# A change to a kernel

A Trainium2 kernel in raw Bass. Each change is traced through the code before it is run; then its result is given, and at the end why.

## The inputs

The reference program's inputs, by name, type and shape:

~~~text
x: float32 [16, 128, 256]
ctx_1024: float32 [16, 128, 256]
L0_attn_in_proj_w: float32 [5, 256, 640]
L0_attn_conv_w: float32 [5, 512, 4]
L0_attn_conv_b: float32 [5, 512]
L0_attn_out_proj_w: float32 [5, 512, 256]
L0_attn_ssm_ln_g: float32 [5, 256]
L0_attn_ssm_ln_b: float32 [5, 256]
L0_attn_wq: float32 [256, 1024]
L0_attn_wk: float32 [256, 1024]
L0_attn_wv: float32 [256, 1024]
L0_attn_wo: float32 [1024, 256]
L0_attn_attn_ln_g: float32 [256]
L0_attn_attn_ln_b: float32 [256]
L0_xattn_W_q: float32 [256, 256]
L0_xattn_b_q: float32 [256]
L0_xattn_W_k: float32 [256, 256]
L0_xattn_b_k: float32 [256]
L0_xattn_W_v: float32 [256, 256]
L0_xattn_b_v: float32 [256]
L0_xattn_W_o: float32 [256, 256]
L0_xattn_b_o: float32 [256]
L0_ffn_router_kernel_DE: float32 [256, 8]
L0_ffn_kernel_gating_EDF: float32 [8, 256, 512]
L0_ffn_kernel_up_EDF: float32 [8, 256, 512]
L0_ffn_kernel_down_EFD: float32 [8, 512, 256]
L1_attn_Wq: float32 [256, 256]
L1_attn_Wk: float32 [256, 256]
L1_attn_Wv: float32 [256, 256]
L1_xattn_inv_scale_factor: float32 [1, 1]
L1_xattn_ln1_w: float32 [256]
L1_xattn_ln1_b: float32 [256]
L1_xattn_ln2_w: float32 [256]
L1_xattn_ln2_b: float32 [256]
L1_xattn_ln3_w: float32 [256]
L1_xattn_ln3_b: float32 [256]
L1_xattn_ln4_w: float32 [256]
L1_xattn_ln4_b: float32 [256]
L1_ffn_rhs: float32 [256, 256]
~~~

## The kernel

This version passes the check below. Parts that the changes do not touch are left out, as marked.

~~~python
from contextlib import ExitStack
import concourse.bass as bass
from concourse import mybir
F32 = mybir.dt.float32
F32R = mybir.dt.float32r
BF16 = mybir.dt.bfloat16
I32 = mybir.dt.int32
U32 = mybir.dt.uint32
ALU = mybir.AluOpType
ACT = mybir.ActivationFunctionType
AX = mybir.AxisListType
P = 128
SEQS = 16
D = 256
# ... lines 15 to 26 left out
HI, LO = 0, 1
def product(pe, out, lhs, rhs, start, stop):
    pe.matmul(out, lhs[HI], rhs[HI], start=start, stop=False)
    pe.matmul(out, lhs[HI], rhs[LO], start=False, stop=False)
    return pe.matmul(out, lhs[LO], rhs[HI], start=False, stop=stop)
def stage_load_and_norm(nc, ctx, io, mem):
    X, ACTV, ACT_T, ident, neghalf = mem["x"], mem["act"], mem["act_t"], mem["ident"], mem["neghalf"]
# ... lines 34 to 46 left out
    with nc.Block() as block:
        @block.sync
        def _(sp):
            for g in range(GROUPS):
                sp.dma_start(X[:, GS * g:GS * g + GS, :],
                             io["x"][GS * g:GS * g + GS].rearrange("b t d -> t b d")).then_inc(x_loaded[g], 16)
# ... lines 53 to 74 left out
        def _(dve):
# ... lines 76 to 80 left out
            def turned_low(g):
                for h in (2 * g, 2 * g + 1):
                    dve.wait_ge(tr_copied, h + 1)
                    tokens = slice(2 * h * P, (2 * h + 2) * P)
                    dve.tensor_tensor(ACT_T[LO][:, :, tokens], psum[6 + h % 2][:, :].rearrange("p (k t) -> p k t", k=KD),
                                      ACT_T[HI][:, :, tokens].bitcast(F32), ALU.subtract).then_inc(tr_low, 1)
# ... lines 87 to 117 left out
        def _(act):
            for h in range(SEQS // 2):
                act.wait_ge(tr_ready, h + 1)
                nc.scalar.activation(ACT_T[HI][:, :, 2 * h * P:(2 * h + 2) * P],
# ... lines 122 to 133 left out
def stage_ssm(nc, ctx, io, mem):
    ACTV, ACT_T, ident, neghalf, psum = mem["act"], mem["act_t"], mem["ident"], mem["neghalf"], mem["psum"]
# ... lines 136 to 138 left out
    sb = lambda name, shape, dt=F32: ctx.enter_context(nc.sbuf_tensor(name, shape, dt))
# ... lines 140 to 162 left out
    y_ready = sem("y_ready")
# ... lines 164 to 169 left out
    z_ready = sem("z_ready")
# ... lines 171 to 184 left out
    with nc.Block() as block:
        @block.sync
        def _(sp):
# ... lines 188 to 197 left out
            sp.dma_start(mem["attn_raw"][:, :, :], io["attn_w_laid"].rearrange("a p n -> p a n")).then_inc(mem["attn_w_loaded"], 16)
            with sp.Fori(0, LAST) as layer:
                reload(layer)
            for tile, name in ((mem["attn_g"], "L0_attn_attn_ln_g"), (mem["attn_b"], "L0_attn_attn_ln_b")):
                sp.dma_start(tile[:, :], io[name].unsqueeze(0).broadcast_to([P, D])).then_inc(mem["attn_ln_loaded"], 16)
        @block.tensor
        def _(pe):
            def project(layer, g, first=False):
# ... lines 206 to 215 left out
                for k in range(KD):
                    mm = product(pe, BC[:, :], [x[:, k, INNER:PROJ] for x in w_in], [x[:, k, tokens] for x in ACT_T],
                                 k == 0, k == KD - 1)
                mm.then_inc(bc_ready, 1)
                for c in range(KI):
# ... lines 221 to 225 left out
                    for k in range(KD):
                        mm = product(pe, XS(c)[:, :], [x[:, k, c * P:(c + 1) * P] for x in w_in],
                                     [x[:, k, tokens] for x in ACT_T], k == 0, k == KD - 1)
# ... lines 229 to 239 left out
            def mix_tokens(layer, g, first=False, last=False):
# ... lines 241 to 251 left out
                for h in range(2):
                    if not (first and g == 0):
                        pe.wait_ge(res_ready, n * 2 - 1 + h)
                    for s in range(2):
                        t = (2 * h + s) * P
                        for c in range(KI):
                            mm = product(pe, UWY[h][:, s * D:(s + 1) * D], [x[:, g % 2, c, t:t + P] for x in (u_hi, u_lo)],
# ... lines 259 to 264 left out
                for h in range(2):
# ... lines 266 to 269 left out
                    mm.then_inc(y_ready, 1)
# ... lines 271 to 285 left out
        def _(act):
# ... lines 287 to 314 left out
            def normalise(layer, g):
                n = layer * GROUPS + g
                act.wait_ge(shift_ready, n + 1)
                for h in range(2):
                    for s in range(2):
                        i = 2 * h + s
                        act.activation(res[:, h, s, :], res[:, h, s, :], ACT.Identity, bias=shift[:, i:i + 1],
                                       scale=rstd[:, i:i + 1]).then_inc(z_ready, 1)
# ... lines 323 to 326 left out
            def copy_turned(layer, g, h):
# ... lines 328 to 331 left out
                act.activation(ACT_T[HI][:, :, t:t + 2 * P], bank, ACT.Copy).then_inc(tr_copied, 1)
# ... lines 333 to 364 left out
        def _(dve):
# ... lines 366 to 385 left out
            def norm(layer, g):
                n = layer * GROUPS + g
                for h in range(2):
                    b = g * GS + 2 * h
                    dve.wait_ge(y_ready, n * 2 + h + 1)
# ... lines 391 to 398 left out
                if not (layer_is(layer, 0) and g == 0):
                    dve.wait_ge(z_ready, n * 4)
# ... lines 401 to 406 left out
            def split_w_out(layer):
                dve.wait_ge(names["w_out_split"], layer * 2 + 1)
                dve.tensor_tensor(w_out[LO][:, :, :], mem["w_out_raw"][:, :, :], w_out[HI][:, :, :].bitcast(F32),
                                  ALU.subtract).then_inc(names["w_out_split"], 1)
            def turned_low(layer, g, h):
# ... lines 412 to 414 left out
                dve.tensor_tensor(ACT_T[LO][:, :, t:t + 2 * P], TR[:, :].rearrange("p (k t) -> p k t", k=KD),
                                  ACT_T[HI][:, :, t:t + 2 * P].bitcast(F32), ALU.subtract).then_inc(tr_low, 1)
# ... lines 417 to 419 left out
            def layer_steps(layer):
                first, last = layer_is(layer, 0), layer_is(layer, LAST)
                for g in range(GROUPS):
# ... lines 423 to 431 left out
                    norm(layer, g)
# ... lines 433 to 440 left out
        def _(pool):
            def invert(layer, g):
# ... lines 443 to 450 left out
            def finish(layer, g, h):
                n = layer * GROUPS + g
                b = g * GS + 2 * h
                pool.wait_ge(z_ready, n * 4 + 2 * h + 2)
# ... lines 455 to 476 left out
            def layer_steps(layer):
                first, last = layer_is(layer, 0), layer_is(layer, LAST)
                for g in range(GROUPS):
# ... lines 480 to 482 left out
                    if before:
                        invert(*before)
# ... lines 485 to 497 left out
            invert(LAST, GROUPS - 1)
# ... lines 499 to 505 left out
HEAD = 64
WIDE = HEADS * HEAD
KW = WIDE // P
OCT = KW // 2
def stage_self_attention(nc, ctx, io, mem):
    X, ACTV, ACT_T, ident, neghalf, psum = mem["x"], mem["act"], mem["act_t"], mem["ident"], mem["neghalf"], mem["psum"]
    sb = lambda name, shape, dt=F32: ctx.enter_context(nc.sbuf_tensor("a_" + name, shape, dt))
    sem = lambda name: mem["sems"]("a_" + name)
    pair = lambda name, shape: (sb(name + "_hi", shape, F32R), sb(name + "_lo", shape, F32R))
    w = mem["attn_w"]
    wq, wk, wv = (chunks_of(w, i, KD) for i in range(3))
    wo = chunks_of(w, 3, KW)
    ln_g, ln_b = mem["attn_g"], mem["attn_b"]
# ... lines 519 to 524 stand in the diff
    zg = sb("zg", [P, D])
    v = sb("v", [P, GS, WIDE])
    q_t = sb("q_t", [P, KW, GT])
    k_t = sb("k_t", [P, KW, GT])
    stats, mv, ve = mem["stats"], mem["mv"], mem["ve"]
    job_ready = sem("job_ready")
    job_act, job_dve = sem("job_act"), sem("job_dve")
    s_ready, masked = sem("s_ready"), sem("masked")
    max_ready, exp_ready = sem("max_ready"), sem("exp_ready")
    inv_ready, prob_ready = sem("inv_ready"), sem("prob_ready")
    pt_ready = sem("pt_ready")
    pt_act, pt_dve = sem("pt_act"), sem("pt_dve")
    ot_ready = sem("ot_ready")
    ot_hi, ot_lo = sem("ot_hi"), sem("ot_lo")
    y_ready, y_added = sem("y_ready"), sem("y_added")
    stats_ready, aggr_ready, var_ready, rstd_ready = (sem(n) for n in (
        "stats_ready", "aggr_ready", "var_ready", "rstd_ready"))
    z_ready, zg_ready, shifted, x_ready = sem("z_ready"), sem("zg_ready"), sem("shifted"), sem("x_ready")
    HALF_TICKS = 2 * GS
    HALVES = 2 * GROUPS
    TICKS = HALVES * HALF_TICKS
    JOBS = 2 * OCT + GS
    JOB_TICKS = (0, 0, 1, 1, 2, 2, 3, 3, 4, 5, 6, 7)
    INVERT, NORM, TURN, MEAN, SPLIT, OUT, INVERT_OUT, NORM_OUT = 1, 2, 3, 5, 7, 8, 9, 10
    LAST_TICK = TICKS - 2 + NORM_OUT
    S, JOB, PT = psum[0:2], psum[2:4], psum[4:6]
    OT = lambda U: psum[6 + U % 2][:, :]
    Y = lambda U: psum[6 + U % 2][:, 0:D]
    def place(m):
        half, i = divmod(m, HALF_TICKS)
        return half // 2, half % 2, i // 2, i % 2
# ... lines 556 to 561 stand in the diff
    def tensor(pe, following):
        def job(half, j):
            n = half * JOBS + j
            G, octet = divmod(half, 2)
            if n >= 2:
                pe.wait_ge((job_act, job_dve)[j % 2], n // 2)
            bank = JOB[j % 2]
            if j < 2 * OCT:
                weights, c = (wq, wk)[j % 2], octet * OCT + j // 2
                for k in range(KD):
                    mm = product(pe, bank[:, :], [x[:, k, c * P:(c + 1) * P] for x in weights], [x[:, k, G * GT:(G + 1) * GT] for x in ACT_T],
                                 k == 0, k == KD - 1)
            else:
                t = G * GT + (j - 2 * OCT) * P
                for k in range(KD):
                    mm = product(pe, bank[:, :], [x[:, k, t:t + P] for x in ACT_T],
                                 [x[:, k, octet * BANK:(octet + 1) * BANK] for x in wv], k == 0, k == KD - 1)
            mm.then_inc(job_ready, 1)
# ... lines 580 to 582 left out
        for m in range(LAST_TICK + 1):
            if m < TICKS and m % 2 == 0:
                G, octet, s, _ = place(m)
                if m % HALF_TICKS == 0:
                    jobs = (m // HALF_TICKS) * (JOBS // 2) + OCT
                    pe.wait_ge(job_act, jobs)
                    pe.wait_ge(job_dve, jobs)
                if m >= 2:
                    pe.wait_ge(masked, m)
                for i in range(4):
                    for par in range(2):
                        rows = slice(par * HEAD, (par + 1) * HEAD)
                        mm = pe.matmul(S[par][:, i * P:(i + 1) * P], q_t[rows, OCT * octet + i, s * P:(s + 1) * P],
                                       k_t[rows, OCT * octet + i, s * P:(s + 1) * P], start=True, stop=True,
# ... lines 597 to 600 left out
            if 0 <= t < TICKS:
# ... lines 602 to 608 left out
            if 0 <= t < TICKS and t % 2 == 1:
                G, octet, s, _ = place(t)
                U = t // 2
                if t % HALF_TICKS == 1:
                    jobs = (t // HALF_TICKS + 1) * (JOBS // 2)
                    pe.wait_ge(job_act, jobs)
                    pe.wait_ge(job_dve, jobs)
                if U >= 2:
                    pe.wait_ge(y_added, U - 1)
                pe.wait_ge(pt_dve, U + 1)
                pe.wait_ge(pt_act, U + 1)
                for i in range(4):
                    for par in range(2):
                        head = octet * 8 + 2 * i + par
                        mm = pe.matmul(OT(U)[par * HEAD:(par + 1) * HEAD, i * P:(i + 1) * P],
                                       v[:, s, head * HEAD:(head + 1) * HEAD], prob_t[:, (t - 1 + par) % 4, i, :],
                                       start=True, stop=True, tile_position=(0, par * HEAD))
                mm.then_inc(ot_ready, 1)
            unit = behind(m, OUT)
            if unit:
                U, G, octet, s = unit
# ... lines 630 to 636 stand in the diff
                job(half, j)
            following(pe, m)
    def scalar(act, following):
        def job(half, j):
            G, octet = divmod(half, 2)
            act.wait_ge(job_ready, half * JOBS + j + 1)
            if j < 2 * OCT:
                act.activation(q_t[:, octet * OCT + j // 2, :], JOB[0][:, :], ACT.Copy, scale=HEAD ** -0.5).then_inc(job_act, 1)
            else:
                act.activation(v[:, j - 2 * OCT, octet * BANK:(octet + 1) * BANK], JOB[0][:, :], ACT.Copy).then_inc(job_act, 1)
        for j in range(0, JOBS, 2):
            job(0, j)
        for m in range(LAST_TICK + 1):
            if m < TICKS:
                act.wait_ge(max_ready, m + 1)
                for i in range(4):
                    e = act.activation(prob[:, m % 4, i, :], prob[:, m % 4, i, :], ACT.Exp,
                                       bias=neg_max[:, m % 4, i:i + 1], accum_out=total[:, m % 4, i:i + 1])
                e.then_inc(exp_ready, 1)
            t = m - TURN
            if 0 <= t < TICKS and t % 2 == 1:
# ... lines 658 to 664 stand in the diff
                if U > 1:
                    act.wait_ge(y_ready, U - 1)
                act.activation(o_t_hi[:, U % 2, :, :], OT(U).rearrange("p (i k) -> p i k", i=OCT), ACT.Copy).then_inc(ot_hi, 1)
            for half, j in jobs_at(m):
                if j % 2 == 0:
                    job(half, j)
            following(act, m)
    def vector(dve, following):
        def job(half, j):
            G, octet = divmod(half, 2)
            dve.wait_ge(job_ready, half * JOBS + j + 1)
            out = k_t[:, octet * OCT + j // 2, :] if j < 2 * OCT else v[:, j - 2 * OCT, octet * BANK:(octet + 1) * BANK]
            dve.tensor_copy(out, JOB[1][:, :]).then_inc(job_dve, 1)
        def measure(b):
# ... lines 679 to 686 left out
        for m in range(LAST_TICK + 1):
            if m < TICKS:
                dve.wait_ge(s_ready, m + 1)
                if m >= 4:
                    dve.wait_ge(pt_ready, m - 3)
                dve.tensor_tensor(prob[:, m % 4, :, :], S[m % 2][:, :].rearrange("p (i k) -> p i k", i=4),
                                  mem["causal"][:, :].unsqueeze(1).broadcast_to([P, 4, P]), ALU.add).then_inc(masked, 1)
                dve.wait_ge(masked, m + 1)
                dve.tensor_reduce(neg_max[:, m % 4, :], prob[:, m % 4, :, :], AX.X, ALU.max,
                                  negate=True).then_inc(max_ready, 1)
            t = m - INVERT
            if 0 <= t < TICKS:
                dve.wait_ge(exp_ready, t + 1)
                dve.reciprocal(inv[:, t % 4, :], total[:, t % 4, :]).then_inc(inv_ready, 1)
            t = m - TURN
# ... lines 702 to 720 stand in the diff
                    dve.wait_ge(y_added, U + 1)
                    measure(b)
            unit = behind(m, NORM_OUT)
            if unit and unit[2]:
                U, G, octet, s = unit
                b = G * GS + s
                i = b % 2
                dve.wait_ge(rstd_ready, b + 1)
                dve.tensor_scalar(z[:, i, :], res[:, i, :], mv[:, i, 0:1], ve[:, i:i + 1],
                                  ALU.subtract, ALU.mult).then_inc(z_ready, 1)
            for half, j in jobs_at(m):
                if j % 2 == 1:
                    job(half, j)
            following(dve, m)
    def gpsimd(pool, following):
        def finish(b):
            pool.wait_ge(z_ready, b + 1)
# ... lines 738 to 746 left out
        for m in range(LAST_TICK + 1):
            t = m - NORM
            if 0 <= t < TICKS:
# ... lines 750 to 752 left out
            unit = behind(m, INVERT_OUT)
            if unit and unit[2]:
                b = unit[1] * GS + unit[3]
# ... lines 756 to 759 left out
            unit = behind(m, NORM_OUT)
            if unit and unit[2]:
                finish(unit[1] * GS + unit[3])
            following(pool, m)
    return {"tensor": tensor, "scalar": scalar, "vector": vector, "gpsimd": gpsimd, "jobs": HALVES * JOBS, "job_ready": job_ready, "masked": masked,
# ... lines 765 to 775 left out
ACT_T_COLS = 2 * KD * SEQS * P
LOW_COLS = SEQS * D + ACT_T_COLS
# ... lines 778 to 781 left out
PAIR = 2
# ... lines 783 to 785 left out
BY_PAIR = {
    "project_k": 1291, "project_v": 1427, "copy_v": 1123, "measure": 0, "invert": 1016, "norm": 1292, "turn_z": 1578,
    "copy_z": 1232, "project_q": 1855, "copy_q": 1585, "add_bias": 2700, "measure_next": 3280, "invert_next": 3874,
    "copy_k": 1010, "norm_next": 3627, "turn_next": 4085, "copy_next": 3815, "logits": 4297, "copy_logits": 3943,
    "copy_k_odd": 1048}
BY_SEQ = {
    "scores": (2088,), "maxima": (1750, 1886, 2072, 1906), "exps": (2038, 2087, 2196, 2101),
    "turn_probs": (2405, 2496, 2757, 2721), "invert_sums": (2008, 2067, 2198, 2117), "outputs": (2920,),
    "share_out": (2436, 2536, 2823, 2701), "project_o": (2967,), "add": (2682,), "copy_probs": (2263, 2260, 2499, 2360),
    "copy_out": (2597,)}
DVE_COPIES = (2,)
KEPT = (("next_z", [P, 2, D], F32), ("next_t", [P, KD, 2 * P], F32), ("router", [P, KD * EXPERTS], F32),
        ("logit", [P, SEQS, EXPERTS], F32), ("iota", [P, SEQS, EXPERTS], F32), ("nought", [P, D], F32), ("ones", [P, P], F32),
        ("either", [P, SEQS + 1, EXPERTS], BF16), ("earlier", [P, P], BF16), ("ones_bf", [P, P], BF16),
        ("before_e", [P, EXPERTS, EXPERTS], F32), ("fills", [P, SEQS], F32), ("lane", [P, P], BF16), ("lane_no", [P, 1], F32),
        ("spare", [P, 1], F32), ("tile_start", [P, SLOT_TILES + 1], F32), ("seq_no", [P, CHOICES * SEQS], F32))
# ... lines 802 to 811 stand in the diff
    places = []
    for phase in phases:
        if phase in BY_SEQ:
            places += [(at + BEAT * b, b, r, phase) for r, at in enumerate(BY_SEQ[phase]) for b in range(SEQS)]
        elif phase in BY_PAIR:
            skipped = EARLY if phase in EARLY_TICKS else 0
            places += [(BY_PAIR[phase] + 2 * BEAT * G, G, 0, phase) for G in range(skipped, PAIRS)]
    return [(phase, n, r) for at, n, r, phase in sorted(places) if first <= at < last]
def stage_cross_attention(nc, low, high, io, mem, attention, cross_handles):
    X, ident, neghalf, psum = mem["x"], mem["ident"], mem["neghalf"], mem["psum"]
    sb = lambda part, name, shape, dt=F32: part.enter_context(nc.sbuf_tensor("x_" + name, shape, dt))
    sem = lambda name: mem["sems"]("x_" + name)
    sem2 = mem["used_again"]
    w = sb(low, "w", [P, 3, KD * D])
    context = sb(low, "context", [P, 2, KD, PT])
    bv = sb(low, "bv", [P, D])
    columns = sb(low, "columns", [P, 8, KD])
    bq, bk, bq_scaled, bk_odd, sel = (columns[:, i, :] for i in range(5))
    neg_max, total, inv = (sb(low, name, [P, 2, TILES, 4]) for name in ("neg_max", "total", "inv"))
    mv, rstd = sb(low, "mv", [P, SEQS, 2]), sb(low, "rstd", [P, SEQS])
    sb(low, "rest", [P, D - 8 * KD - 3 * 8 * TILES - 3 * SEQS])
    w_o = sb(low, "w_o", [P, KD * D])
    sb(low, "rest_2", [P, 2 * D])
    z = sb(low, "z", [P, PAIR, D])
    z_t = sb(low, "z_t", [P, KD, PT])
# ... lines 837 to 845 stand in the diff
        kept[name] = sb(high, "kept_" + name, shape, dt)
    sb(high, "rest_4", [P, REST - KEPT_COLS])
    prob, prob_t = sb(high, "prob", [P, 2, TILES, 4, P]), sb(high, "prob_t", [P, 2, TILES, 4, P])
    w_loaded = [sem(f"w{i}_loaded") for i in range(4)]
    ctx_loaded = [sem(f"ctx_loaded{i}") for i in range(2)]
    bias_loaded, bv_loaded, bo_loaded = sem("bias_loaded"), sem("bv_loaded"), sem("bo_loaded")
    k_even, bk_odd_ready = sem("k_even"), sem("bk_odd_ready")
    bq_ready, sel_ready, v_cleared = sem("bq_ready"), sem("sel_ready"), sem("v_cleared")
    measured, var_ready, rstd_ready = sem("measured"), sem("var_ready"), sem("rstd_ready")
    centred, z_ready, xb_ready = sem("centred"), sem("z_ready"), sem("xb_ready")
    tr_ready, zt_copied = sem("tr_ready"), sem("zt_copied")
    q_ready, k_ready, v_ready = sem("q_ready"), sem("k_ready"), sem("v_ready")
    q_copied, k_copied, v_copied = sem("q_copied"), sem("k_copied"), sem("v_copied")
# ... lines 859 to 863 left out
    y_ready, y_added = sem("y_ready"), sem("y_added")
# ... lines 865 to 870 left out
    S, PT_BANK = psum[0:4], psum[4:6]
    job_bank = lambda n: psum[2] if n < EARLY else psum[6]
    OT, Y = psum[7][:, 0:D], psum[7][:, D:2 * D]
# ... lines 874 to 878 left out
    def sync(sp):
# ... lines 880 to 882 left out
            sp.dma_start(mem["x_rows"][G * PT:(G + 1) * PT].rearrange("(b t) d -> t b d", t=P),
                         X[:, G * PAIR:(G + 1) * PAIR, :]).then_inc(x_stored, 16)
        load = lambda i, name: sp.dma_start(w[:, i, :], io["L0_xattn_" + name + "_laid"]).then_inc(w_loaded[i], 16)
        def load_context(G):
            sp.dma_start(context[:, G % 2, :, :], io["ctx_t_laid"][:, :, G * PT:(G + 1) * PT]).then_inc(ctx_loaded[G % 2], 16)
        sp.dma_start(X[:, :, :], io["x"].rearrange("b t d -> t b d")).then_inc(mem["attn_ln_loaded"], 16)
        sp.wait_ge(attention["y_added"], 3 * SEQS // 2)
        load(0, "W_k")
        load_context(0)
        for tile, name in ((bq, "b_q"), (bk, "b_k")):
            sp.dma_start(tile[:, :], io["L0_xattn_" + name + "_laid"]).then_inc(bias_loaded, 16)
        load(1, "W_v")
        sp.dma_start(bv[:, :], io["L0_xattn_b_v"].unsqueeze(0).broadcast_to([P, D])).then_inc(bv_loaded, 16)
# ... lines 896 to 901 stand in the diff
                store_rows(G - BEHIND - 2)
            sp.wait_ge(v_ready, G - 1)
            load_context(G)
            if G == 3:
                sp.wait_ge(attention["x_ready"], SEQS)
                sp.dma_start(w_o[:, :], io["L0_xattn_W_o_laid"]).then_inc(w_loaded[3], 16)
                sp.dma_start(router[:, :], io["router_laid"]).then_inc(router_loaded, 16)
            if G >= 3:
                mem["load_expert"](sp, G - 3)
        for e in range(PAIRS - 3, EXPERTS):
            mem["load_expert"](sp, e)
        sp.wait_ge(nought_ready, 1)
        sp.dma_start(mem["z_rows"][SEQS * P:SEQS * P + P], kept["nought"][:, :]).then_inc(spares_stored, 16)
# ... lines 915 to 919 left out
    def gpsimd(pool, steps):
# ... lines 921 to 935 left out
                pool.affine_select(out=kept["earlier"][:, :], in_=kept["earlier"][:, :], compare_op=ALU.is_ge, fill=0.0, base=-1,
                                   pattern=[[1, P]], channel_multiplier=-1).then_inc(consts, 1)
                pool.affine_select(out=kept["before_e"][:, :, :], in_=kept["before_e"][:, :, :], compare_op=ALU.is_ge, fill=0.0,
                                   base=-1, pattern=[[1, EXPERTS], [-1, EXPERTS]], channel_multiplier=0).then_inc(consts, 1)
            elif n == 4:
                numbers(kept["fills"][:, :], [[P, SEQS]]).then_inc(consts, 1)
                numbers(kept["lane"][:, :], [[1, P]]).then_inc(consts, 1)
                numbers(kept["tile_start"][:, :], [[P, SLOT_TILES + 1]]).then_inc(consts, 1)
            elif n == 5:
                numbers(kept["seq_no"][:, :], [[0, CHOICES], [1, SEQS]]).then_inc(consts, 1)
                numbers(kept["lane_no"][:, :], [[0, 1]], 1).then_inc(consts, 1)
                numbers(kept["spare"][:, :], [[0, 1]], 1, SEQS * P).then_inc(consts, 1)
# ... lines 948 to 958 stand in the diff
                    for handle in attention["handles"]:
                        pool.sem_clear(handle)
            elif phase == "norm":
                if n > 0:
                    pool.wait_ge(tr_ready, n)
                pool.tensor_tensor(z[:, :, :], X[:, at, :], wide(mv[:, at, 0]), ALU.subtract).then_inc(centred, 1)
                pool.wait_ge(centred, n + 1)
                pool.wait_ge(rstd_ready, n + 1)
                pool.tensor_tensor(z[:, :, :], z[:, :, :], wide(rstd[:, at]), ALU.mult).then_inc(z_ready, 1)
            elif phase == "share_out":
                pool.wait_ge(inv_ready[r], n + 1)
                pool.tensor_tensor(prob[:, n % 2, r, :, :], prob[:, n % 2, r, :, :],
                                   inv[:, n % 2, r, :].unsqueeze(2).broadcast_to([P, 4, P]), ALU.mult).then_inc(prob_ready[r], 1)
            elif phase == "add_bias":
# ... lines 973 to 977 left out
            elif phase == "invert_next":
# ... lines 979 to 981 left out
    def vector(dve, steps):
        def measure(n, stats, mv, ve, stepped, var_ready):
# ... lines 984 to 992 left out
        for phase, n, r in steps:
            if phase == "selections":
# ... lines 995 to 999 left out
            elif phase == "measure":
                dve.wait_ge(attention["x_ready"], (n + 1) * PAIR)
                measure(n, stats, mv, rstd, measured, var_ready)
            elif phase == "copy_k":
# ... lines 1004 to 1011 left out
                if n == 0:
                    dve.wait_ge(bq_ready, 1)
                dve.wait_ge(q_ready, n + 1)
                if n >= 2:
                    dve.wait_ge(s_ready[TILES - 1], (n - 1) * PAIR)
                for k in range(KD):
                    qc = dve.tensor_scalar(q_t[:, n % 2, k, :], job_bank(n)[:, k * PT:(k + 1) * PT], XHEAD ** -0.5, bq_scaled[:, k:k + 1],
                                           ALU.mult, ALU.add)
                qc.then_inc(q_copied, 1)
            elif phase == "copy_probs" and r in DVE_COPIES:
                copy_probs(dve.tensor_copy, dve, n, r)
            elif phase == "copy_v":
                dve.wait_ge(v_ready, n + 1)
# ... lines 1025 to 1031 stand in the diff
                    heads_of = lambda x: x.rearrange("p s (h a d) -> p s h a d", a=2, d=XHEAD)[:, :, :, par, :]
                    vc = dve.tensor_tensor(heads_of(v[:, n % 2, par, :, :]),
                                           heads_of(job_bank(n)[:, :].rearrange("p (s d) -> p s d", s=PAIR)),
                                           heads_of(bv[:, :].unsqueeze(1).broadcast_to([P, PAIR, D])), ALU.add)
                vc.then_inc(v_copied, 1)
            elif phase == "norm_next":
                dve.wait_ge(mem["e_rstd_ready"], n + 1)
                if n >= 1:
                    dve.wait_ge(next_turned, n)
                    dve.wait_ge(z_stored, 16 * n)
                for s in range(PAIR):
                    b = n * PAIR + s
                    zn = dve.tensor_scalar(next_z[:, s, :], X[:, b, :], mem["mv"][:, b, 0:1], mem["ve"][:, b:b + 1],
# ... lines 1045 to 1061 left out
            elif phase == "copy_out":
                dve.wait_ge(ot_ready, n + 1)
                dve.tensor_copy(o[:, :, :], OT.rearrange("p (k t) -> p k t", k=KD)).then_inc(o_ready, 1)
            elif phase == "add":
                dve.wait_ge(y_ready, n + 1)
                dve.wait_ge(xb_ready, n // PAIR + 1)
                dve.tensor_tensor(X[:, n, :], Y, X[:, n, :], ALU.add).then_inc(y_added, 1)
            elif phase == "measure_next":
                dve.wait_ge(y_added, (n + 1) * PAIR)
                measure(n, mem["stats"], mem["mv"], mem["ve"], mem["e_stats_ready"], mem["e_var_ready"])
    def scalar(act, steps):
        for phase, n, r in steps:
# ... lines 1074 to 1094 left out
    def tensor(pe, steps):
        for phase, n, r in steps:
            if phase == "project_k":
                if n == 0:
                    pe.wait_ge(w_loaded[0], 16)
                elif n == EARLY:
                    pe.wait_ge(attention["y_added"], 2 * SEQS - 1)
# ... lines 1102 to 1120 left out
            elif phase == "turn_z":
                pe.wait_ge(z_ready, n + 1)
# ... lines 1123 to 1154 left out
            elif phase == "scores":
# ... lines 1156 to 1161 left out
                else:
                    pe.wait_ge(attention["masked"], 4 * SEQS)
# ... lines 1164 to 1172 left out
            elif phase == "turn_probs":
# ... lines 1174 to 1177 left out
                else:
                    pe.wait_ge(attention[("pt_dve", "pt_act")[r % 2]], 2 * SEQS)
# ... lines 1180 to 1182 left out
            elif phase == "outputs":
# ... lines 1184 to 1187 left out
                else:
                    pe.wait_ge(attention["y_added"], 2 * SEQS)
                for copied in pt_copied:
                    pe.wait_ge(copied, 2 * n + 2)
                for i in range(4):
                    c, par = divmod(i, 2)
                    for r in range(TILES):
                        rows = slice(r * ROWT, (r + 1) * ROWT)
                        mm = pe.matmul(OT[rows, c * P:(c + 1) * P],
                                       v[:, G % 2, par, s, c * P + r * ROWT:c * P + (r + 1) * ROWT], prob_t[:, n % 2, r, i, :],
                                       start=(par == 0), stop=(par == 1), tile_position=(0, r * ROWT))
                mm.then_inc(ot_ready, 1)
            elif phase == "project_o":
                if n == 0:
                    pe.wait_ge(w_loaded[3], 16)
                pe.wait_ge(o_ready, n + 1)
                for k in range(KD):
                    mm = pe.matmul(Y, o[:, k, :], wo[:, k, :], start=(k == 0), stop=(k == KD - 1))
                mm.then_inc(y_ready, 1)
    phases = {
# ... lines 1208 to 1214 stand in the diff
            steps[engine](eng, early_turns(m, phases[engine]))
            if m in LEAD:
                steps[engine](eng, turns(phases[engine], LEAD[m - 1] if m - 1 in LEAD else -1, LEAD[m]))
        return then
    def rest(engine, eng):
        steps[engine](eng, turns(phases[engine], LEAD[max(LEAD)], float("inf")))
    return {"sync": sync, "following": following, "rest": rest, "logits_copied": logits_copied, "z_stored": z_stored,
            "x_stored": x_stored, "spares_stored": spares_stored, "consts": consts, "handles": cross_handles}
def stage_experts(nc, ctx, io, mem, cross):
    X, ident, psum = mem["x"], mem["ident"], mem["psum"]
    sb = lambda name, shape, dt=F32: ctx.enter_context(nc.sbuf_tensor("e_" + name, shape, dt))
    sem = lambda name: mem["sems"]("e_" + name)
# ... lines 1227 to 1287 left out
    Y = psum[7][:, 0:D]
# ... lines 1289 to 1292 left out
    def sync(sp):
# ... lines 1294 to 1297 left out
        for G in range(GROUPS):
            sp.dma_start(context[:, G * GS:(G + 1) * GS, :], io["ctx_1024"][G * GS:(G + 1) * GS].rearrange(
                "b t d -> t b d")).then_inc(c_loaded[G], 16)
        sp.dma_start(gains[:, :, :], io["qk_gains_laid"]).then_inc(p_loaded, 16)
        sp.dma_start(factor[:, :], io["L1_xattn_inv_scale_factor"].broadcast_to([P, 1])).then_inc(p_loaded, 16)
        for i, name in enumerate(("ln3_w", "ln3_b", "ln4_w", "ln4_b")):
            sp.dma_start(rows4[:, i, :], io["L1_xattn_" + name].unsqueeze(0).broadcast_to([P, D])).then_inc(p_loaded, 16)
        sp.wait_ge(sum_ready, 1)
        for i, name in enumerate(("Wq", "Wk", "Wv")):
            sp.dma_start(mem["l_w"][:, i, :], io["L1_attn_" + name + "_laid"]).then_inc(l_loaded, 16)
        sp.dma_start(wf[:, :, :], io["rhs_laid"]).then_inc(l_loaded, 16)
# ... lines 1309 to 1348 left out
    def tensor(pe):
# ... lines 1350 to 1391 left out
        def down(t, at):
# ... lines 1393 to 1395 left out
            for f in range(KF):
                mm = pe.matmul(Y, h_t[:, t % 2, f, :], W[:, bass.ds(at + (DOWN_AT + f * D), D)],
# ... lines 1398 to 1440 left out
    def scalar(act):
# ... lines 1442 to 1474 left out
        def copy_y(t):
# ... lines 1476 to 1479 left out
            act.activation(y[:, t % 3, :], Y, ACT.Copy, scale=weight[:, t:t + 1]).then_inc(y_copied, 1)
# ... lines 1481 to 1659 left out
def pair_norm(nc, ctx, mem, name):
    norm = {"neghalf": mem["neghalf"]}
    for what, shape in (("stats", [P, SEQS, 6]), ("mv", [P, SEQS, 2]), ("ve", [P, SEQS]), ("neg_mean", [P, SEQS]), ("shift", [P, SEQS])):
        norm[what] = ctx.enter_context(nc.sbuf_tensor(f"{name}_{what}", shape, F32))
    for what in ("measured", "var_ready", "neg_mean_ready", "rstd_ready", "shift_ready", "z_ready"):
        norm[what] = mem["sems"](f"{name}_{what}")
    return norm
def pair_measure(dve, norm, G, row):
    seqs = range(G * PAIR, (G + 1) * PAIR)
    for i, b in enumerate(seqs):
        dve.bn_stats(norm["stats"][:, b, :], row(i)).then_inc(norm["measured"], 1)
    dve.wait_ge(norm["measured"], G * 2 * PAIR + PAIR)
    for b in seqs:
        dve.bn_aggr(norm["mv"][:, b, :], norm["stats"][:, b, :]).then_inc(norm["measured"], 1)
    dve.wait_ge(norm["measured"], (G + 1) * 2 * PAIR)
def pair_invert(pool, norm, G, neg_one):
    at = slice(G * PAIR, (G + 1) * PAIR)
    pool.wait_ge(norm["var_ready"], G + 1)
    pool.tensor_tensor(norm["neg_mean"][:, at], norm["mv"][:, at, 0], neg_one[:, :], ALU.mult).then_inc(norm["neg_mean_ready"], 1)
    pool.tensor_tensor(norm["ve"][:, at], norm["ve"][:, at], norm["neghalf"][:, 0:PAIR], ALU.pow).then_inc(norm["rstd_ready"], 1)
    pool.wait_ge(norm["neg_mean_ready"], G + 1)
    pool.wait_ge(norm["rstd_ready"], G + 1)
    pool.tensor_tensor(norm["shift"][:, at], norm["neg_mean"][:, at], norm["ve"][:, at], ALU.mult).then_inc(norm["shift_ready"], 1)
def pair_apply(act, norm, G, row, out):
    act.wait_ge(norm["shift_ready"], G + 1)
    for i in range(PAIR):
        b = G * PAIR + i
        act.activation(out(i), row(i), ACT.Identity, bias=norm["shift"][:, b:b + 1],
                       scale=norm["ve"][:, b:b + 1]).then_inc(norm["z_ready"], 1)
def stage_second_layer(nc, ctx, io, mem, out):
    X, ident, psum = mem["x"], mem["ident"], mem["psum"]
    sb = lambda name, shape, dt=F32: ctx.enter_context(nc.sbuf_tensor("l_" + name, shape, dt))
# ... lines 1692 to 1726 left out
    TR, Q, S, O, CT, CS, CO, F = psum
# ... lines 1728 to 1731 left out
    with nc.Block() as block:
# ... lines 1733 to 1741 left out
        def _(pool):
# ... lines 1743 to 1745 left out
            for phase, G in in_turn("invert_a", "invert_x", "add_b4", "invert_o", "gain_o", "invert_f", "add_f"):
# ... lines 1747 to 1750 left out
                elif phase == "add_b4":
                    pool.wait_ge(norm_x["z_ready"], (G + 1) * PAIR)
# ... lines 1753 to 1755 left out
                elif phase == "gain_o":
                    pool.wait_ge(norm_o["z_ready"], (G + 1) * PAIR)
# ... lines 1758 to 1764 left out
        def _(pe):
# ... lines 1766 to 1784 left out
            for phase, G in in_turn("turn_a", "project_q", "project_v", "scores", "turn_probs", "outputs", "turn_x", "cscores",
                                    "turn_cprobs", "coutputs", "turn_f", "multiply"):
                if phase == "turn_a":
                    pe.wait_ge(norm_a["z_ready"], (G + 1) * PAIR)
# ... lines 1789 to 1821 left out
                elif phase == "turn_x":
                    pe.wait_ge(norm_x["z_ready"], (G + 1) * PAIR)
# ... lines 1824 to 1834 left out
                elif phase == "coutputs":
                    pe.wait_ge(cpt_copied, G + 1)
                    if G > 0:
                        pe.wait_ge(norm_o["z_ready"], G * PAIR)
# ... lines 1839 to 1928 left out
        def _(dve):
# ... lines 1930 to 1932 left out
            def widen_var(norm, at, factor, plus):
                dve.tensor_scalar(norm["ve"][:, at], norm["mv"][:, at, 1], factor, plus, ALU.mult, ALU.add).then_inc(norm["var_ready"], 1)
            for phase, G in in_turn("measure_a", "maxima", "invert_sums", "add", "measure_x", "cmaxima", "square_sums", "measure_o",
# ... lines 1936 to 1978 left out
                elif phase == "scale_f":
                    dve.wait_ge(norm_f["z_ready"], (G + 1) * PAIR)
# ... lines 1981 to 2002 left out
def decoder(nc, io, out):
    ctx = ExitStack()
    with ctx:
        sb = lambda name, shape, dt=F32: ctx.enter_context(nc.sbuf_tensor(name, shape, dt))
# ... lines 2007 to 2009 left out
        with nc.sbuf_tensor("ssm_u_hi", [P, 2, KI, GT], F32R) as u_hi:
# ... lines 2011 to 2034 left out
        with nc.sbuf_tensor("attn_raw", [P, 4, KD * WIDE], F32) as attn_raw:
# ... lines 2036 to 2044 left out
        with ExitStack() as ssm_ctx:
# ... lines 2046 to 2059 left out
            def load_w_in(sp, layer):
                sp.dma_start(w_in_raw[:, :, :], io["L0_attn_in_proj_w"][bass.ds(layer, 1)].rearrange(
                    "l (k p) n -> p (l k) n", p=P)).then_inc(names["w_in_loaded"], 16)
            def load_w_out(sp, layer):
                sp.dma_start(w_out_raw[:, :, :], io["L0_attn_out_proj_w"][bass.ds(layer, 1)].rearrange(
                    "l (k p) n -> p (l k) n", p=P)).then_inc(names["w_out_loaded"], 16)
            def load_conv(sp, layer):
                sp.dma_start(conv_w[:, :, :], io["conv_w_laid"][bass.ds(layer, 1)].rearrange(
                    "l p c t -> p (l c) t")).then_inc(names["conv_loaded"], 16)
                sp.dma_start(conv_b[:, :], io["conv_b_laid"][bass.ds(layer, 1)].rearrange(
                    "l p c -> p (l c)")).then_inc(names["conv_loaded"], 16)
            def load_ln(sp, layer):
                for tile, name in ((ln_g, "L0_attn_ssm_ln_g"), (ln_b, "L0_attn_ssm_ln_b")):
                    sp.dma_start(tile[:, :], io[name][bass.ds(layer, 1), :].broadcast_to([P, D])).then_inc(
                        names["ln_loaded"], 16)
            def prefetch_ssm(sp):
                load_w_in(sp, 0)
                load_conv(sp, 0)
                sp.dma_start(decay[:, :], io["decay"]).then_inc(names["decay_loaded"], 16)
# ... lines 2079 to 2083 left out
            stage_load_and_norm(nc, ctx, io, mem)
            stage_ssm(nc, ssm_ctx, io, mem)
# ... lines 2086 to 2089 left out
        def load_expert(eng, e):
            eng.dma_start(mem["expert_raw"][:, e * EXPERT_COLS:(e + 1) * EXPERT_COLS], io["experts_laid"][e]).then_inc(
# ... lines 2092 to 2102 left out
        with attn_ctx:
            mem["sems"] = listed(attention_sems)
            attention = stage_self_attention(nc, attn_ctx, io, mem)
        attention["handles"] = attention_sems
        with ExitStack() as low, ExitStack() as high:
            mem["sems"] = listed(cross_sems)
            cross = stage_cross_attention(nc, low, high, io, mem, attention, cross_sems)
        experts_ctx = ExitStack()
        esb = lambda name, shape, dt=F32: experts_ctx.enter_context(nc.sbuf_tensor(name, shape, dt))
        with experts_ctx:
# ... lines 2113 to 2125 left out
            with ExitStack() as stage_ctx:
                stage_ctx.enter_context(nc.sbuf_tensor("kept_here", [P, KEPT_COLS], F32))
                experts = stage_experts(nc, stage_ctx, io, mem, cross)
                with nc.Block() as block:
# ... lines 2130 to 2134 left out
                    def _(pool):
                        attention["gpsimd"](pool, cross["following"]("gpsimd"))
# ... lines 2137 to 2139 left out
                    def _(dve):
                        attention["vector"](dve, cross["following"]("vector"))
# ... lines 2142 to 2144 left out
                    def _(act):
                        attention["scalar"](act, cross["following"]("scalar"))
# ... lines 2147 to 2149 left out
                    def _(pe):
                        attention["tensor"](pe, cross["following"]("tensor"))
                        cross["rest"]("tensor", pe)
                        experts["tensor"](pe)
            with ExitStack() as stage_ctx:
                mem["sems"] = lambda name: cross_sems.pop() if cross_sems else sem(name)
                stage_second_layer(nc, stage_ctx, io, mem, out)
def kernel(**inputs):
    import numpy as np
# ... lines 2159 to 2161 left out
    laid = {name: np.ascontiguousarray(a) for name, a in inputs.items()}
    laid["conv_w_laid"] = np.ascontiguousarray(laid.pop("L0_attn_conv_w").reshape(SSM_LAYERS, KI, P, TAPS).transpose(0, 2, 1, 3))
    laid["conv_b_laid"] = np.ascontiguousarray(laid.pop("L0_attn_conv_b").reshape(SSM_LAYERS, KI, P).transpose(0, 2, 1))
    laid["attn_w_laid"] = np.stack([laid.pop(f"L0_attn_{w}").reshape(k, P, -1).transpose(1, 0, 2).reshape(P, -1)
                                    for w, k in (("wq", KD), ("wk", KD), ("wv", KD), ("wo", KW))])
    feature_rows = lambda a: a.reshape(-1, P, a.shape[-1]).transpose(1, 0, 2).reshape(P, -1)
    for name in ("W_q", "W_k", "W_v", "W_o"):
        laid[f"L0_xattn_{name}_laid"] = np.ascontiguousarray(feature_rows(laid.pop("L0_xattn_" + name).T))
    for name in ("b_q", "b_k"):
        laid[f"L0_xattn_{name}_laid"] = np.ascontiguousarray(laid.pop("L0_xattn_" + name).reshape(KD, P).T)
    laid["router_laid"] = np.ascontiguousarray(feature_rows(laid.pop("L0_ffn_router_kernel_DE")))
    laid["experts_laid"] = np.stack([np.concatenate(
        [feature_rows(laid[f"L0_ffn_kernel_{w}"][e]) for w in ("gating_EDF", "up_EDF", "down_EFD")], axis=1)
        for e in range(EXPERTS)])
    for w in ("gating_EDF", "up_EDF", "down_EFD"):
        del laid[f"L0_ffn_kernel_{w}"]
    for name in ("Wq", "Wk"):
        laid[f"L1_attn_{name}_laid"] = np.ascontiguousarray(feature_rows(laid.pop("L1_attn_" + name)))
    laid["L1_attn_Wv_laid"] = np.ascontiguousarray(feature_rows(laid.pop("L1_attn_Wv").T))
    laid["qk_gains_laid"] = np.ascontiguousarray(np.stack(
        [laid.pop("L1_xattn_" + name).reshape(KD, P).T for name in ("ln1_w", "ln1_b", "ln2_w", "ln2_b")], axis=1))
# ... lines 2183 to 2188 stand in the diff
    out = nc.dram_tensor("out_x", (SEQS, P, D), F32, kind="ExternalOutput").ap()
    decoder(nc, io, out)
    ran = run_bass_kernel_spmd(nc, [{f"in_{name}": a for name, a in laid.items()}], core_ids=[0])
    return ran.results[0]["out_x"]
~~~

## The check

Each version is built for the chip and then run in the instruction-level simulator with its race detector on. The run must end, and the outputs must be finite and agree with the reference within bounds. A version can fail by a data race, a semaphore race, a deadlock, NaN or inf, wrong values, a read of memory that it has not written, or a refusal by the build. The simulator fills memory that was never written with NaN and refuses most reads of bytes that still belong to an earlier tile. The race detector takes semaphore waits and drains, with what follows from them, as order. Queue order serves between TensorE's matmuls and transposes, except in the row-tile case below; on another engine it does not order a compute instruction's write after an earlier compute instruction's read, whatever the distance. It also counts as data races, when nothing orders them, two engines on one PSUM bank and 32-partition quadrant, reads included; two matmuls from different row tiles of one tiling mode into one bank and quadrant; and two Pool instructions in which different Q7 cores both read or both write the same 16 partitions, the cores being counted from each operand's start partition. A wait on an engine's compute instruction covers its earlier compute instructions. Most reads of SBUF or PSUM bytes last written under another tensor's name are refused, padding included.

## Change 1, to the kernel above

~~~diff
--- before.py
+++ after.py
@@ -519,6 +519,7 @@
     prob = sb("prob", [P, 4, 4, P])
     prob_t = sb("prob_t", [P, 4, 4, P])
     o_t_hi, o_t_lo = sb("o_t_hi", [P, 2, OCT, P], F32R), sb("o_t_lo", [P, OCT, P], F32R)
+    o_t_lows = (o_t_lo[:, :, :], ACT_T[LO][:, 1, 0:OCT * P].rearrange("p (c k) -> p c k", c=OCT))
     neg_max, total, inv = (sb(name, [P, 4, 4]) for name in ("neg_max", "total", "inv"))
     res = sb("res", [P, 2, D])
     z = sb("z", [P, 2, D])
@@ -556,6 +557,10 @@
     def behind(m, ticks):
         t = m - ticks
         return (t // 2, *place(t)[:3]) if t % 2 == 0 and 0 <= t < TICKS else None
+    def split_at(m):
+        early = m in (TICKS + SPLIT - 5, TICKS + SPLIT - 3)
+        unit = behind(m, SPLIT - 1 if early else SPLIT)
+        return unit if early or not unit or unit[0] < TICKS // 2 - 2 else None
     def jobs_at(m):
         half, i = divmod(m, HALF_TICKS)
         return [(half + 1, j) for j in range(JOBS) if JOB_TICKS[j] == i] if half < HALVES - 1 else []
@@ -630,7 +635,7 @@
                 pe.wait_ge(ot_hi, U + 1)
                 pe.wait_ge(ot_lo, U + 1)
                 for c in range(OCT):
-                    mm = product(pe, Y(U), [o_t_hi[:, U % 2, c, :], o_t_lo[:, c, :]], [x[:, octet * OCT + c, :] for x in wo],
+                    mm = product(pe, Y(U), [o_t_hi[:, U % 2, c, :], o_t_lows[U % 2][:, c, :]], [x[:, octet * OCT + c, :] for x in wo],
                                  c == 0, c == OCT - 1)
                 mm.then_inc(y_ready, 1)
             for half, j in jobs_at(m):
@@ -658,7 +663,7 @@
                 act.wait_ge(pt_ready, t + 1)
                 act.activation(prob_t[:, t % 4, :, :], PT[1][:, :].rearrange("p (i k) -> p i k", i=4),
                                ACT.Copy).then_inc(pt_act, 1)
-            unit = behind(m, SPLIT)
+            unit = split_at(m)
             if unit:
                 U = unit[0]
                 act.wait_ge(ot_ready, U + 1)
@@ -702,19 +707,21 @@
             if 0 <= t < TICKS and t % 2 == 0:
                 dve.wait_ge(pt_ready, t + 1)
                 dve.tensor_copy(prob_t[:, t % 4, :, :], PT[0][:, :].rearrange("p (i k) -> p i k", i=4)).then_inc(pt_dve, 1)
-            unit = behind(m, SPLIT)
+            unit = split_at(m)
             if unit:
                 U = unit[0]
                 dve.wait_ge(ot_hi, U + 1)
-                if U > 0:
-                    dve.wait_ge(y_ready, U)
-                dve.tensor_tensor(o_t_lo[:, :, :], OT(U).rearrange("p (i k) -> p i k", i=OCT),
+                if U > 1:
+                    dve.wait_ge(y_ready, U - 1)
+                dve.tensor_tensor(o_t_lows[U % 2], OT(U).rearrange("p (i k) -> p i k", i=OCT),
                                   o_t_hi[:, U % 2, :, :].bitcast(F32), ALU.subtract).then_inc(ot_lo, 1)
             unit = behind(m, OUT)
             if unit:
                 U, G, octet, s = unit
                 b = G * GS + s
                 dve.wait_ge(y_ready, U + 1)
+                if octet and b >= 2:
+                    dve.wait_ge(z_ready, b - 1)
                 out = res[:, b % 2, :] if octet else ACTV[:, b, :]
                 dve.tensor_tensor(out, Y(U), ACTV[:, b, :], ALU.add).then_inc(y_added, 1)
                 if octet:
@@ -802,10 +809,10 @@
 KEPT_COLS = 2112
 EARLY = 2
 BEHIND = 2
-EARLY_TICKS = {"clear_v": (56, 56), "selections": (57, None), "measure": (56, 59), "invert": (56, 59), "norm": (57, 60), "project_k": (57, 61), "copy_k": (57, 61),
+EARLY_TICKS = {"selections": (57, None), "measure": (56, 59), "invert": (56, 59), "norm": (57, 60), "project_k": (57, 61), "copy_k": (57, 61),
                "copy_k_odd": (57, 61), "project_v": (58, 62), "copy_v": (58, 62), "turn_z": (59, 63), "copy_z": (59, 63),
                "project_q": (60, 64), "copy_q": (60, 64)}
-LEAD = {72: 0}
+LEAD = {71: 2000}
 def early_turns(m, phases):
     return [(phase, n, 0) for phase in EARLY_TICKS if phase in phases for n in range(EARLY) if EARLY_TICKS[phase][n] == m]
 def turns(phases, first, last):
@@ -837,9 +844,10 @@
     q_t = sb(low, "q_t", [P, 2, KD, PT])
     k_t = sb(low, "k_t", [P, 2, 2, KD, PT])
     v = sb(low, "v", [P, 2, 2, PAIR, D])
+    sb(low, "low_halves", [P, OCT * P])
     o, bo, stats = sb(low, "o", [P, KD, P]), sb(low, "bo", [P, D]), sb(low, "stats", [P, SEQS, 6])
     wk, wv, wq, wo = (t.rearrange("p (k n) -> p k n", k=KD) for t in (w[:, 0, :], w[:, 1, :], w[:, 2, :], w_o[:, :]))
-    sb(low, "rest_3", [P, ACT_T_COLS - 26 * D - 6 * SEQS])
+    sb(low, "rest_3", [P, ACT_T_COLS - 26 * D - 6 * SEQS - OCT * P])
     mem["expert_raw"] = high.enter_context(nc.sbuf_tensor("expert_raw", [P, EXPERTS * EXPERT_COLS], F32))
     kept = mem["kept"] = {}
     for name, shape, dt in KEPT:
@@ -896,6 +904,7 @@
         load(2, "W_q")
         load_context(1)
         sp.wait_ge(attention["job_ready"], attention["jobs"])
+        sp.dma_start(v[:, :, :, :, :].rearrange("p g a s d -> p (g a s d)"), io["noughts"]).then_inc(v_cleared, 16)
         sp.dma_start(bo[:, :], io["L0_xattn_b_o"].unsqueeze(0).broadcast_to([P, D])).then_inc(bo_loaded, 16)
         for G in range(2, PAIRS):
             if G >= BEHIND + 2:
@@ -948,11 +957,7 @@
         for phase, n, r in steps:
             at = slice(n * PAIR, (n + 1) * PAIR)
             wide = lambda t: t.unsqueeze(2).broadcast_to([P, PAIR, D])
-            if phase == "clear_v":
-                if n == 0:
-                    pool.wait_ge(attention["job_ready"], attention["jobs"])
-                    pool.memset(v[:, :, :, :, :], 0.0).then_inc(v_cleared, 1)
-            elif phase == "invert":
+            if phase == "invert":
                 pool.wait_ge(var_ready, n + 1)
                 pool.tensor_tensor(rstd[:, at], rstd[:, at], neghalf[:, 0:PAIR], ALU.pow).then_inc(rstd_ready, 1)
                 if n == PAIRS - 1:
@@ -1025,7 +1030,7 @@
                 if n == 0:
                     dve.wait_ge(bv_loaded, 16)
                 if n < 2:
-                    dve.wait_ge(v_cleared, 1)
+                    dve.wait_ge(v_cleared, 16)
                 else:
                     dve.wait_ge(ot_ready, (n - 1) * PAIR)
                 for par in range(2):
@@ -1208,7 +1213,7 @@
         "tensor": ("project_k", "project_v", "turn_z", "project_q", "scores", "turn_probs", "outputs", "project_o", "turn_next", "logits"),
         "scalar": ("copy_k_odd", "copy_z", "exps", "copy_probs"),
         "vector": ("selections", "measure", "copy_k", "copy_q", "copy_v", "maxima", "invert_sums", "copy_probs", "copy_out", "add", "measure_next", "norm_next", "copy_next", "copy_logits"),
-        "gpsimd": ("clear_v", "invert", "norm", "share_out", "add_bias", "invert_next")}
+        "gpsimd": ("invert", "norm", "share_out", "add_bias", "invert_next")}
     steps = {"tensor": tensor, "scalar": scalar, "vector": vector, "gpsimd": gpsimd}
     def following(engine):
         def then(eng, m):
@@ -2183,6 +2188,7 @@
     laid["rhs_laid"] = np.ascontiguousarray(laid.pop("L1_ffn_rhs").T.reshape(KD, P, D).transpose(1, 0, 2))
     laid["ctx_t_laid"] = np.ascontiguousarray(laid["ctx_1024"].reshape(SEQS * P, KD, P).transpose(2, 1, 0))
     steps = np.arange(P)[None, :] - np.arange(P)[:, None]
+    laid["noughts"] = np.zeros((P, 4 * PAIR * D), np.float32)
     laid["decay"] = np.where(steps >= 0, np.float64(-0.5) ** np.maximum(steps, 0), 0.0).astype(np.float32)
     io = {name: nc.dram_tensor(f"in_{name}", a.shape, mybir.dt.from_np(a.dtype), kind="ExternalInput").ap()
           for name, a in laid.items()}
~~~

### Trace

1. The hunks, in diff order:
 - `o_t_lows`: the low half of the attention output gets two slots, `o_t_lo` and `ACT_T[LO][:, 1, 0:OCT * P]`.
 - `split_at`: two late splits move one tick earlier.
 - PE `product` reads `o_t_lows[U % 2]`.
 - The ACT split uses `split_at`.
 - The DVE split uses `split_at`, waits on `y_ready` at `U - 1` and writes the alternating slot; a `z_ready` wait is added at OUT.
 - `EARLY_TICKS` loses `clear_v`; `LEAD` becomes `{71: 2000}`.
 - `low` gains `low_halves`, and `rest_3` shrinks.
 - The sync queue zeroes `v` by DMA, with `v_cleared` +16.
 - Pool loses `clear_v`, and the `copy_v` wait becomes 16.
 - The phase tuple loses `clear_v`; the host adds `noughts`.

2. Constants. `JOB_TICKS` has 12 entries and JOBS = 2*OCT + GS, which fits OCT = 4, GS = 4, GROUPS = 4. Then HALF_TICKS = 8, TICKS = 64, LAST_TICK = 72 and U runs 0..31. With KD = 2, GT = 512.

3. Does the new slot destroy activations that jobs still need? Columns 0:512 belong to G = 0, read by the jobs of halves 0 and 1. Half 1's jobs are issued at m = 0..7, the last at `JOB_TICKS` = 7. The first write of slot 1 is U = 1 at m = 9. DVE first waits on `ot_hi` 2, which ACT raises after `ot_ready` 2. PE's outputs for U = 1 (t = 3, m = 8 if that `t` is `m - MEAN`; the line is left out) follow those jobs in its queue. The Trainium skill's TensorE page says matmuls start and complete in program order, so the reads are finished. Later halves read columns 512 and up.

4. Reuse of both slots. Split U waits on `y_ready` U-1, so products 0..U-2 are complete. U = 2 waits for 1 (product 0, slot 0); U = 3 for 2 (product 1, slot 1); U = 31 for 30 (product 29, slot 1). The reader waits on `ot_lo` U+1. `o_t_hi` has the same two slots and the same wait on ACT. DVE's earlier read of an `o_t_hi` slot is covered too, because product U-2 waited on `ot_lo`. The operand is a [P, 4, 128] view of `ACT_T[LO]`, a tensor already used as a low half in `product`; one DVE input is PSUM and one SBUF.

5. `split_at`. Early ticks are 64+7-5 = 66 and 68. `behind(66, 6)` gives t = 60, U = 30; `behind(68, 6)` gives U = 31. The regular ticks 67 and 69 return None because U < 30 fails. U = 29 remains at 65. Each split happens once and in order, on both engines.

6. Can the early split deadlock? At m = 66 DVE needs `ot_hi` 31, hence PE outputs U = 30, which need `y_added` 29, from OUT 28 at m = 64. `y_ready` 29 comes from product 28 at m = 64. At m = 68, outputs 31 need `y_added` 30, from OUT 29 at m = 66, and the split needs `y_ready` 30 from product 29 at m = 66. There is no cycle. Banks: split 30 reads bank 6 while product 29 writes bank 7; product 30 into bank 6 waits on `ot_hi` and `ot_lo` 31.

7. Does moving the split lose an order? Formerly split U at 2U+7 followed the `z` of unit U-2 at 2U+6, so `ot_lo`, then PE, then `y_ready` U+1 ordered the write of `res[:, b % 2]` after that read. Now split 30 precedes the `z` of U = 28 within m = 66, so OUT 30 (b = 14) would have lost that cover. The added wait is `z_ready` 13, raised by b = 12 at m = 66. OUT 31 (b = 15) waits for 14, from b = 13 at m = 68. Both increments are issued before the waits, and the wait also precedes `measure(b)`, which rewrites `mv` and `ve`. The hazard closes on `dve.wait_ge(z_ready, b - 1)`.

8. Layout of `low`. The first part is 1536+1024+256+256+512+512 = 4096 columns, the size of ACTV. Then `z` 512, `z_t` 512, `q_t` 1024, `k_t` 2048 and `v` 2048 come to 6144. If HI then LO follow ACTV (allocation left out), `ACT_T[LO][:, 1, 0]` is at 4096+2048 = 6144, exactly where `low_halves` of 512 begins. No line writes `low_halves`, so PE reads those bytes under the ACT_T name. The tail 256+256+96+928 ends at 8192, so the total is unchanged.

9. Moved tensors. `stats` now lies on LO k = 1 columns 1024..1119. `measure` 0 runs at m = 56, after DVE waited on `job_ready` 96 for the last odd job at m = 55. `bo` is loaded after `job_ready` reaches all jobs. `o` is written only in `copy_out`, after the tick loop.

10. Zeroing `v`. `noughts` is 4*2*256 = 2048 columns of float32, and `v` flattens to 2*2*2*256 = 2048. The DMA follows the wait on all 96 jobs, and `v` covers LO k = 0, clear of the new slot. The Trainium skill's DMA page says only the full 16 means landed; `copy_v` for n < 2 waits for 16. The removed Pool block carried only its `job_ready` wait. `noughts` enters `laid` before `io` is built.

11. `LEAD`. At m = 71 each engine runs planned steps below 2000, before attention's m = 72, where DVE makes `z` for b = 15 and Pool finishes it. Could a step need `x_ready` 16? BEAT is left out, but `copy_v` G = 2 at 1123+4*BEAT waits for `ot_ready` 2. That needs DVE's own `copy_probs` for b = 1 at 2499+BEAT, so BEAT exceeds 458 in a passing order. Then `measure` G = 7 is at 14*BEAT > 6400. Below 2000 are only the b = 0 maxima at 1750, 1886 and 1906, and possibly `measure` G = 2, which needs only `x_ready` 6.

12. Those maxima need `scores` b = 0 at 2088, which PE runs in `rest`. PE has no attention work at m = 72 (its last product is at m = 70), and `scores` is its first planned step. Its printed wait, `masked` 64, is already met; other waits there are left out. DVE then proceeds to `z` for b = 15. `neg_max` lies in ACTV row 11, whose last printed read was OUT at m = 54. The maxima lines are left out, so any further output of theirs cannot be checked.

13. Clears. Pool clears the attention handles under `invert` n = 7, behind `var_ready` 8, which DVE reaches after all its attention waits.

14. Weighing. No fault follows from the printed lines. The riskiest new access is OUT's write of `res` after the early split, closed by the `z_ready` wait; next is slot 1 in `ACT_T[LO]`, closed by `ot_hi` and by the gap in `low`. What remains open is the unseen `scores` and maxima lines. The forecast is a pass.

Verdict before the run: it passes the check (chance of passing: 83 in 100).

### Result

The version passed the check. It also gave the right result on a Trainium2 chip.

## Why change 1 passed

A near version failed with a data race:

~~~text
RaceCondition: Single-core race (core 0)
WRITE(a_res) without proper synchronization with prior op READ(a_res) which is DVE instruction #998, but this WRITE is only synchronized with DVE instructions through #996.
Prior Instruction I-5996 : DVE TensorScalarPtr wait:S[a_rstd_ready]>=13 out=[dt.float32@a_z_set:[[512, 128], [1, 256]]] in=[dt.float32@a_res_set:[[512, 128], [1, 256]], dt.float32@mv_set:[[32, 128], [1, 1]], dt.float32@ve_set:[[16, 128], [1, 1]]] op0=AluOpType.subtract reverse0=False op1=AluOpType.mult reverse1=False apply_transpose=False is_tensor_scalar_addr=False is_scalar_tensor_tensor=False is_tensor_tensor_scan=False negate_second_output=False  update:S[a_z_ready]++1
[cut]
~~~

From that version to this one:

~~~diff
--- before.py
+++ after.py
@@ -721,4 +721,6 @@
                 b = G * GS + s
                 dve.wait_ge(y_ready, U + 1)
+                if octet and b >= 2:
+                    dve.wait_ge(z_ready, b - 1)
                 out = res[:, b % 2, :] if octet else ACTV[:, b, :]
                 dve.tensor_tensor(out, Y(U), ACTV[:, b, :], ALU.add).then_inc(y_added, 1)
~~~

The riskiest point is OUT's write `out = res[:, b % 2, :]`. `split_at` moves the splits of U = 30 and U = 31 from m = 67 and 69 to m = 66 and 68. In the passing kernel, split U at m = 2U+7 followed the `z` read for U-2 at m = 2U+6. Its `ot_lo`, then PE's product, then `y_ready`, so ordered OUT's write after that read. In the new code split 30 precedes the `z` of b = 12 within m = 66, so that chain no longer covers it.

`dve.wait_ge(z_ready, b - 1)` restores the order: b = 14 waits for 13, which the `z` of b = 12 raises; b = 15 waits for 14.

The near version differs only by that wait. Its message names the read: `S[a_rstd_ready]>=13` is b + 1 for b = 12, and it updates `S[a_z_ready]`. The write is not named in full; it is likely OUT 30, b = 14, on the same slot, covered only through #996 while the read is #998.

The deciding rule comes from the stated check: a queue other than TensorE's does not order a compute instruction's write after an earlier compute instruction's read. The message shows it applied on DVE. The version also gave the right result on a chip; the near version on a chip is not run.

The trace in hindsight. The forecast was right. Step 7 decided it: it named the lost cover for b = 14, the counts 13 and 14, and the wait that closes both, and the near version's message shows that race for the read of b = 12. Step 2 inferred its constants, step 3 placed the outputs by an assumed `MEAN`, and step 8 assumed that HI then LO follow ACTV. Step 11 bounded BEAT without its value, and step 12 left the `scores` and maxima lines open. The pass settles those doubts for the simulator, and the chip run gave the right result too.

To carry over. When a step that raises a semaphore is moved earlier on a DVE queue, list the earlier reads that its increment used to cover, and check that each later overwrite of those bytes still has a wait reaching them.
